# A change to a kernel

A Trainium2 kernel in Tile. Each change is traced through the code before it is run; then its result is given, and at the end why.

## The inputs

From the reference program:

~~~python
kernel_name = 'mk_conv_preact_d4_conv_nhwc16_321fe6'
~~~

The reference program's inputs, by name, type and shape:

~~~text
x: float32 [1024, 16, 16, 16]
L0_conv_core0: float32 [1, 16, 16, 16]
L0_conv_core1: float32 [16, 16, 16, 16]
L0_conv_core2: float32 [16, 16, 16, 1]
L1_conv_conv1_w: float32 [16, 1, 3, 3]
L1_conv_conv1_b: float32 [16]
L1_conv_conv2_w: float32 [16, 1, 3, 3]
L1_conv_conv2_b: float32 [16]
L1_conv_fc0_w: float32 [128, 48]
L1_conv_fc0_b: float32 [128]
L1_conv_fc1_w: float32 [16, 128]
L1_conv_fc1_b: float32 [16]
L2_conv_filters: float32 [3, 3, 16, 16]
L2_conv_bias: float32 [16]
L3_conv_conv1_w: float32 [16, 1, 3, 3]
L3_conv_conv1_b: float32 [16]
L3_conv_conv2_w: float32 [16, 1, 3, 3]
L3_conv_conv2_b: float32 [16]
L3_conv_fc0_w: float32 [128, 48]
L3_conv_fc0_b: float32 [128]
L3_conv_fc1_w: float32 [16, 128]
L3_conv_fc1_b: float32 [16]
~~~

## The kernel

This version passes the check below. Parts that the changes do not touch are left out, as marked.

~~~python
from collections import defaultdict
from contextlib import ExitStack
import concourse.bass as bass
import concourse.tile as tile
from concourse import mybir
from concourse._compat import with_exitstack
from concourse.masks import make_identity
F32 = mybir.dt.float32
BF16 = mybir.dt.bfloat16
AF = mybir.ActivationFunctionType
ALU = mybir.AluOpType
AX = mybir.AxisListType
ENG = mybir.EngineType
ORDERED = {ENG.PE, ENG.DVE, ENG.Activation, ENG.Pool, ENG.SP}
PSUM = bass.MemoryType.PSUM
B, S, C = 1024, 16, 16
P = 128
NB = 512
NCH = B // NB
NL = 32
HID = 128
GN_EPS = 1e-5
ALIVE = 0.1
TERMS = [
# ... lines 25 to 34 left out
XPATS = [(0, 1), (2, None), (None, 0), (1, 2)]
# ... lines 36 to 45 left out
    tiles = defaultdict(lambda: [None, None])
# ... lines 47 to 50 left out
TRIPLES = [
# ... lines 52 to 56 left out
NSLOT = 24
def triple(wo):
    k, w = divmod(3 * wo, S)
    if w >= S - 2:
        n = 2 if w == S - 1 else 3
        return n, 12 + 3 * n
    return w % 2, 6 * k + 3 * (w % 2)
def channel(q, k, g):
    return 12 * q + 3 * ((k - g) % 4) + k
@with_exitstack
def conv_preact_kernel(ctx: ExitStack, tc: tile.TileContext, a: dict, out: bass.AP):
    nc = tc.nc
    V, A, G, T = nc.vector, nc.scalar, nc.gpsimd, nc.tensor
    ctx.enter_context(tc.manual_schedule(engines=ORDERED))
    const = ctx.enter_context(tc.tile_pool(name="const", bufs=1))
    big = ctx.enter_context(tc.tile_pool(name="big", bufs=1))
    dram = ctx.enter_context(tc.tile_pool(name="dram", bufs=1, space=bass.MemoryType.DRAM))
    XN = [big.tile([P, NL, NB], F32, tag=f"xn{i}", name=f"xn{i}") for i in range(2)]
    xf = [
        [dram.tile([8, 4, P, NB], F32, tag=f"xf{l}_{n}", name=f"xf{l}_{n}") for n in range(NCH)]
        for l in range(5)
    ]
    xf[3] = xf[2]
    xr = [dram.tile([2, S, P, NB], F32, tag=f"xr{n}", name=f"xr{n}") for n in range(NCH)]
    pool = {}
    def stage(es, sb, ps):
        for key, sizes, kw in (("sb", sb, {}), ("ps", ps, {"space": PSUM})):
            p = es.enter_context(
                tc.tile_pool(name=f"{key}{len(pool)}", bufs=1, reuse_waits="tile", **kw)
            )
            pool[key] = p, sizes
        pool[len(pool)] = None
    def work(shape, tag, name, dt=F32):
        p, sizes = pool["sb"]
        return p.tile(shape, dt, tag=tag, name=name, bufs=sizes[tag])
    either = [0]
    def bank(shape, tag, name):
        p, sizes = pool["ps"]
        if tag == "mw":
            either[0] ^= 1
            tag = "mw"[either[0]]
        return p.tile(shape, F32, tag=tag, name=name, bufs=sizes[tag])
    def psum(shape, name):
        return bank(shape, shared[0], name)
    flip, on_vector, shared = [0], [False], ["m"]
    def evac(dst, src):
        flip[0] ^= 1
        if flip[0] and not on_vector[0]:
            A.copy(dst, src)
        else:
            V.tensor_copy(dst, src)
    ident = const.tile([P, P], F32, tag="ident", name="ident")
    make_identity(nc, ident)
    def cst(name, shape, dt=F32):
        return const.tile(shape, dt, tag=name, name=name)
# ... lines 112 to 159 left out
    def nca_weights(pre, room):
        L = {}
        fz = dram.tile([3, S + 2, HID], F32, tag=pre + "fz", name=pre + "fz")
        L["wy"] = wy = dram.tile([3, 4, 2, S, NSLOT, HID], F32, tag=pre + "wy", name=pre + "wy")
        L["pack"] = dram.tile([P, 833], F32, tag=pre + "pk", name=pre + "pk")
        flat = room.rearrange("p n b -> p (n b)")
        def tmp(rows, line, lo, n):
            return flat[0:rows, NB * line + lo : NB * line + lo + n]
        fc0n, fc1n = tmp(HID, 0, 0, 48), tmp(16, 0, 64, HID)
        ones, cb, b0 = tmp(16, 0, 192, 48), tmp(48, 0, 240, 1), tmp(HID, 0, 241, 1)
# ... lines 170 to 210 left out
        def dense0():
            pt = psum([16, 3, HID], pre + "pt")
            for s in range(3):
                T.transpose(pt[:, s], fc0n[:, 16 * s : 16 * s + 16], ident)
            evac(fc0t, pt.rearrange("p s k -> p (s k)"))
            G.dma_start(
                fz[:, 1 : S + 1].rearrange("s h k -> h s k"), fc0t.rearrange("p (s k) -> p s k", s=3)
            )
            G.dma_start(fz[:, 0], zero[0:3])
            G.dma_start(fz[:, S + 1], zero[0:3])
        def bias_lines():
            pf = psum([48, 3 * HID], pre + "pf")
            T.matmul(pf, ones, fc0t, start=True, stop=True)
            V.tensor_scalar(fcb, pf, cb, None, ALU.mult)
        def bias_rows():
            pb = psum([HID, 256], pre + "pb")
            for s in range(3):
                T.matmul(
                    pb, fcb[:, HID * s : HID * s + HID], ind[:, s], start=s == 0, stop=s == 2
                )
            V.tensor_scalar(pk[:, 513:769], pb, b0, None, ALU.add)
        def dense1():
            pt = psum([P, 16], pre + "pt1")
            T.transpose(pt, fc1n, ident[0:16, 0:16])
            V.memset(pk[:, 769:833], 0.0)
            for par in range(2):
                evac(pk[:, 769 + 48 * par : 785 + 48 * par], pt)
        def xpats():
            xw = pk[:, 0:512].rearrange("p (n k) -> p n k", n=4)
            for n, pat in enumerate(XPATS):
                for v, s in enumerate(pat):
                    if s is not None:
                        G.dma_start(xw[16 * v : 16 * v + 16, n], fz[s, 1 : S + 1])
            for g in range(1, 4):
                G.dma_start(pk[32 * g : 32 * g + 32, 0:513], pk[0:32, 0:513])
            G.dma_start(L["pack"], pk)
# ... lines 247 to 280 left out
        def slots(n, i):
            return [6 * k + 3 * n + i for k in range(3)] if n < 2 else [12 + 3 * n + i]
        turn = [0]
# ... lines 284 to 299 left out
                def make(f=f, e=e):
                    pe = [bank([P, NB], "w", pre + "pe") for _ in range(2)]
                    for g in range(4):
                        rows = slice(64 * (g // 2), 64 * (g // 2) + 36)
                        T.matmul(
                            pe[g % 2][rows], tp[32 * g : 32 * g + 9, n, f], fs[32 * g : 32 * g + 9],
                            start=True, stop=True,
                        )
                    for g in range(4):
                        rows = slice(64 * (g // 2), 64 * (g // 2) + 36)
                        A.copy(e[rows, NB * (g % 2) : NB * (g % 2) + NB], pe[g % 2][rows])
                def send(e=e, uses=uses):
                    for k, s, v in uses:
                        for hh in range(2):
                            r0 = 64 * hh + 12 * k
                            G.dma_start(
                                wy.rearrange("q g v h s k -> v s (q g) h k")[
                                    v, s, :, 8 * hh : 8 * hh + 8
                                ],
                                e[r0 : r0 + 12].rearrange("p (h k) -> p h k", h=8),
                            )
                steps += [make, send]
            return steps
        steps = [inputs, dense0, bias_lines, bias_rows, dense1, taps, order, xpats]
# ... lines 324 to 355 left out
        def spread():
            for y in range(3):
                V.tensor_copy(fw[:, y], fn[:, y].rearrange("p (w v) o -> p w o v", v=2))
            for wh in range(2):
                V.tensor_copy(hw[:, wh, :, :, 1 - wh], hn[:, wh])
        return spread
    g_dram = dram.tile([2, 4, 2, 2 * S, S, P], F32, tag="g_dram", name="g_dram")
    c_dram = dram.tile([2, 16, 512], F32, tag="c_dram", name="c_dram")
    m_dram = dram.tile([16, P, 2, NB], F32, tag="m_dram", name="m_dram")
    PRODUCTS = [
# ... lines 366 to 373 left out
    MIXED = [(4, 2, 3, 1), (5, 0, 1, 1), (6, 0, 3, 1), (2, 2, 0, -1), (1, 1, 3, -1)]
    def part_tile(p):
        flat = XN[p % 2].rearrange("p n b -> p (n b)")
        x = flat[:, 0:8192].rearrange("p (b t n i) -> p b t n i", b=2, t=4, n=2)
        e = flat[:, 8192:14336].rearrange("p (k t i) -> p k t i", k=3, t=4)
        return x, e
# ... lines 380 to 412 left out
        def sums():
            c = c0.rearrange("p (b s t) o -> p s b (t o)", b=2, s=2)
            for a2 in range(2):
                G.memset(ra[a2], 0.0)
                G.tensor_copy(ra[a2][:, :, a2], c)
                G.dma_start(c_dram[a2], ra[a2].rearrange("p s m b f -> p (s m b f)"))
            st0["R"] = work([P, 2, 256], "R", "R")
            for g in range(4):
                G.dma_start(
                    st0["R"][32 * g : 32 * g + 32].rearrange("p s f -> p (s f)"),
                    c_dram.rearrange("a k f -> (a k) f"),
                )
# ... lines 425 to 451 left out
        def all_gs(ih, tag):
            return [
                (1, lambda h=h, o=o: gs(h, ih, o, 4, tag)) for h in range(2) for o in range(2) for _ in range(2)
            ]
        return [cores, sums] + all_gs(0, "w"), all_gs(1, "mw")
    def line_sum(parts, name, own, dear=False):
        st = {}
        def first():
            if own:
                st["t"], st["q"] = parts[0](), parts[1]()
                return add(1)()
            st["t"] = work([P, 2, NB], "t4", name)
            V.tensor_tensor(st["t"], parts[0](), parts[1](), ALU.add)
        def add(i):
            def go():
                x = st["q"] if own else parts[i]()
                if own and not dear and i + 1 < len(parts):
                    st["q"] = parts[i + 1]()
                V.tensor_tensor(st["t"], st["t"], x, ALU.add)
                if own and dear and i + 1 < len(parts):
                    st["q"] = parts[i + 1]()
            return go
        def last():
            st["s"] = work([P, NB], "s", name + "s")
            V.tensor_tensor(st["s"], st["t"][:, 0], st["t"][:, 1], ALU.add)
        x = 1.2 if dear else 0.0
        return st, [(1.2 + 2 * x, first)] + [(1.2 + x, add(i)) for i in range(2, len(parts))] + [(0.8, last)]
    def squares(X, l0, n, on_act):
        def piece(l):
            def go():
                q = work([P, 2, NB], "t4", "sq")
                if on_act:
                    A.activation(q, X[:, l : l + 2], AF.Square)
                else:
                    V.tensor_tensor(q, X[:, l : l + 2], X[:, l : l + 2], ALU.mult)
                return q
            return go
        return [piece(l) for l in range(l0, l0 + n, 2)]
    def each(X, l0, n, m, op):
        def piece(l):
            def go():
                part = X[:, l : l + 2]
                V.tensor_tensor(part, part, m().unsqueeze(1).broadcast_to([P, 2, NB]), op)
            return (1.2, go)
        return [piece(l) for l in range(l0, l0 + n, 2)]
    def by_rows(steps):
        return [steps[8 * wh + h] for h in range(8) for wh in range(2)]
    def held(st, q=0):
        def copy():
            st["m", q] = work([P, NB], "s", "m")
            A.copy(st["m", q], st["p"])
        return (0, copy)
    def woven(steps, *more):
        out = []
        for i, step in enumerate(steps):
            out.append(step)
            out += [(0, x) if callable(x) else x for n, x in more if n == i + 1]
        return out
    def rstd(st, rows=slice(0, P)):
        def root():
            st["t"] = work([P, NB], "s", "t")
            A.activation(st["t"][rows], st["ve"][rows], AF.Sqrt)
        def newton():
            ve, t = st["ve"][rows], st["t"][rows]
            st["r"] = work([P, NB], "n", "r")
            r = st["r"][rows]
            V.reciprocal(r, t)
            V.tensor_tensor(t, r, r, ALU.mult)
            V.tensor_tensor(t, t, ve, ALU.mult)
            V.tensor_scalar(t, t, -0.5, 1.5, ALU.mult, ALU.add)
            V.tensor_tensor(r, r, t, ALU.mult)
        return [2, root, 3, (6, newton)]
    def norm_lines(X, on_act=True):
        parts = [lambda l=l: X[:, l : l + 2] for l in range(0, NL, 2)]
        s1, steps = line_sum(parts, "s1", False)
        s2, more = line_sum(squares(X, 0, NL, on_act), "s2", True, not on_act)
        st = {}
        def mean():
            st["p"] = psum([P, NB], "pmean")
            T.matmul(st["p"], gm_wc, s1["s"], start=True, stop=True)
        def var():
            st["v"] = psum([P, NB], "pvar")
            T.matmul(st["v"], gm_wc, s2["s"], start=True, stop=True)
        def keep():
            st["ve"] = work([P, NB], "n", "ve")
            V.tensor_scalar(st["ve"], st["v"], GN_EPS, None, ALU.add)
        steps = steps + [5, mean, 2, held(st), 2] + each(X, 0, NL, lambda: st["m", 0], ALU.subtract)
        steps += more + [5, var, 2, keep] + rstd(st)
        return steps + by_rows(each(X, 0, NL, lambda: st["r"], ALU.mult))
    def parts_cw(X, on_act):
        st = {}
        N = defaultdict(list)
        for q in range(4):
            l0 = 8 * q
            parts = [lambda l=l: X[:, l : l + 2] for l in range(l0, l0 + 8, 2)]
            s1, more1 = line_sum(parts, "s1", False)
            s2, more2 = line_sum(squares(X, l0, 8, on_act), "s2", True, not on_act)
            N["sums"].append(more1)
            N["sq"].append(each(X, l0, 8, lambda q=q: st["m", q], ALU.subtract) + more2)
            rows = slice(32 * q, 32 * q + 32)
            def mean_q(s1=s1):
                st["p"] = psum([P, NB], "pmean")
                T.matmul(st["p"], gm_cw, s1["s"], start=True, stop=True)
            def var_q(rows=rows, s2=s2):
                st["v"] = psum([P, NB], "pvar")
                T.matmul(
                    st["v"][rows], gv_cw.rearrange("p f j -> p (f j)"), s2["s"],
                    start=True, stop=True,
                )
            def keep_q(rows=rows):
                if "ve" not in st:
                    st["ve"] = work([P, NB], "n", "ve")
                V.tensor_scalar(st["ve"][rows], st["v"][rows], GN_EPS, None, ALU.add)
            def spread_q(rows=rows):
                st["p"] = psum([P, NB], "pr")
                T.matmul(st["p"], sel[rows], st["r"][rows], start=True, stop=True)
# ... lines 568 to 574 left out
    def alone(N, q):
        return (
            N["sums"][q] + [3, N["mean"][q], 1, N["held"][q], 1] + N["sq"][q]
            + [3, N["var"][q], 1, N["keep"][q]]
        )
    def norm_cw(X, on_act):
        st, N = parts_cw(X, on_act)
        sums, sq, hold = N["sums"], N["sq"], N["held"]
        mean, var, keep, spread = N["mean"], N["var"], N["keep"], N["spread"]
        steps = sums[0] + woven(sums[1], (2, mean[0]), (3, hold[0])) + [1] + sq[0]
        for q in (1, 2):
            steps += woven(
                sums[q + 1], (1, var[q - 1]), (3, keep[q - 1]), (3, mean[q]), (4, hold[q])
            ) + [2] + sq[q][:4]
            if q == 1:
                steps += sq[q][4:]
        steps += woven(sq[2][4:], (2, mean[3]), (3, hold[3]))
        steps += woven(sq[3], (2, var[2]), (4, keep[2])) + [5, var[3], 2, keep[3]]
        return steps + rstd(st) + [4] + scaled(N, range(4))
    def scaled(N, qs):
        steps = [N["spread"][qs[0]], 2, N["held"][qs[0]], 2]
        for q in qs:
            mul = N["mul"][q]
            if q < qs[-1]:
                mul = woven(mul, (2, N["spread"][q + 1]), (3, N["held"][q + 1]))
            steps += mul
        return steps
    def load_wc(X, src):
        return [
            lambda wh=wh, h=h: nc.sync.dma_start(X[:, 16 * wh + h : 16 * wh + h + 2], rows_wc(src, wh, h, 2))
            for wh in range(2)
            for h in range(0, S, 2)
        ]
    def load_cw(X, src):
        return [
            lambda q=q, w=w: nc.sync.dma_start(
                X[:, 8 * q + w : 8 * q + w + 2], src[w : w + 2, q].rearrange("w p b -> p w b")
            )
            for q in range(4)
            for w in range(0, 8, 2)
        ]
    def tile_cw(t, i):
        return t[i % 8, i // 8]
    def rows_wc(t, wh, h, n=1):
        t = t[4 * wh : 4 * wh + 4].rearrange("w q (c h) b -> (w q c) h b", h=S)
        return t[:, h : h + n]
    def rows_in(t, w):
        return t[w // 2].rearrange("q (c v h) b -> v (q c) h b", v=2, h=S)[w % 2]
    def input_steps(n, tag, lag, queue):
        st = {}
        slots = XN[1].rearrange("p n b -> p (n b)").rearrange("p (s f) -> p s f", s=8)
        X, E = part_tile(0)
        def load(half, bg):
            b0 = n * NB + bg * P
            queue.dma_start(
                slots[:, 4 * half + bg],
                a["x"][b0 : b0 + P, 8 * half : 8 * half + 8].rearrange("b h w c -> b (h w c)"),
            )
        def stats(half, bg):
            if half == 0 and bg == 0:
                st["b"] = work([P, NB], "s", "bn")[:, 0:384].rearrange(
                    "p (g k f e) -> p g k f e", g=4, k=8, f=2
                )
            x = slots[:, 4 * half + bg].rearrange("p (q g i) -> p q g i", g=8, i=2)
            for g in range(8):
                V.bn_stats(st["b"][:, bg, g, half], x[:, :, g])
        def turn(h, wh):
            pt = bank([P, 4, P], tag[0], "ptin")
            for bg in range(4):
                x = slots[:, 4 * (h // 8) + bg].rearrange("p (h w f) -> p h w f", h=8, w=2)
                T.transpose(pt[:, bg], x[:, h % 8, wh], ident)
            pt = pt.rearrange("p g b -> p (g b)")
            if wh == 0 and h % 8 < 4:
                A.copy(X[:, h // 8, h % 4, 1], pt)
                if h % 4 == 3:
                    G.dma_start(
                        xr[n][0, h - 3 : h + 1].rearrange("h p b -> p h b"), X[:, h // 8, :, 1]
                    )
                return
            if h % 2 == 0:
                st["l"] = work([P, 2, NB], "t4", "lines")
            A.copy(st["l"][:, h % 2], pt)
            if h % 2 == 1:
                G.dma_start(
                    xr[n][wh, h - 1 : h + 1].rearrange("h p b -> p h b"), st["l"]
                )
        def small():
            t = work([P, NB], "n", "small")
            st["mv"] = t[:, 0:64].rearrange("p (g k e) -> p g k e", g=4, k=8)
            st["ve"], st["t"], st["r"] = (
                t[:, 64 + 32 * j : 96 + 32 * j].rearrange("p (g k) -> p g k", g=4) for j in range(3)
            )
            for bg in range(4):
                for g in range(8):
                    V.bn_aggr(st["mv"][:, bg, g], st["b"][:, bg, g])
            V.tensor_scalar(st["ve"], st["mv"][:, :, :, 1], GN_EPS, None, ALU.add)
            A.activation(st["t"], st["ve"], AF.Sqrt)
        def newton():
            ve, t, r = st["ve"], st["t"], st["r"]
            V.reciprocal(r, t)
            V.tensor_tensor(t, r, r, ALU.mult)
            V.tensor_tensor(t, t, ve, ALU.mult)
            V.tensor_scalar(t, t, -0.5, 1.5, ALU.mult, ALU.add)
            V.tensor_tensor(r, r, t, ALU.mult)
        def widen(k):
            st["e", k] = e = work([P, NB], "s", "wide").rearrange("p (g f) -> p g f", g=4)
            src = st["mv"][:, :, :, 0] if k == 0 else st["r"]
            for bg in range(4):
                V.tensor_copy(
                    e[:, bg].rearrange("p (w g i) -> p w g i", w=8, i=2),
                    src[:, bg].unsqueeze(1).unsqueeze(3).broadcast_to([P, 8, 8, 2]),
                )
        def spread(k):
            pt = bank([P, 4, P], tag[0], "ptmr")
            for bg in range(4):
                T.transpose(pt[:, bg], st["e", k][:, bg], ident)
            A.copy(mr[:, k, n], pt.rearrange("p g b -> p (g b)"))
        loads = [lambda half=half, bg=bg: load(half, bg) for half in range(2) for bg in range(4)]
        stat = [[(2.6, lambda half=half, bg=bg: stats(half, bg)) for bg in range(4)] for half in range(2)]
        lines = [
            [(1, lambda h=h, wh=wh: turn(h, wh)) for wh in range(2) for h in range(8 * half, 8 * half + 8)]
            for half in range(2)
        ]
# ... lines 698 to 700 left out
    def normed(p, n, src=None):
        X, E = part_tile(p)
        def op(b, t, k):
            x = X[:, b, t : t + 2, n]
            y = x if k or src is None else X[:, b, t : t + 2, src]
            m = mr[:, k, n].unsqueeze(1).broadcast_to([P, 2, NB])
            V.tensor_tensor(x, y, m, ALU.mult if k else ALU.subtract)
        return [(1.2, lambda b=b, t=t, k=k: op(b, t, k)) for b in range(2) for t in (0, 2) for k in range(2)]
    def combined(p, first):
        X, E = part_tile(p)
        def op(t, k):
            h = slice(t, t + 2)
            x = {(b, n): X[:, b, h, n] for b in range(2) for n in range(2)}
            e = [E[:, j, h] for j in range(3)]
            out, y, z, f = [
                (x[1, 0], x[1, 0], x[0, 0], ALU.subtract),
                (e[0], x[0, 0], x[1, 1], ALU.add),
                (e[2], x[1, 0], e[0], ALU.add),
                (e[1], x[0, 0], x[0, 1], ALU.add),
                (x[0, 1], x[0, 1], x[1, 1], ALU.subtract),
            ][k]
            V.tensor_tensor(out, y, z, f)
# ... lines 723 to 725 left out
    def load_part(p):
        X, E = part_tile(p)
        return [
            lambda n=n, b=b: nc.sync.dma_start(
                X[:, b, :, n],
                xr[n][p // 2, 8 * b + 4 * (p % 2) : 8 * b + 4 * (p % 2) + 4].rearrange("h p b -> p h b"),
            )
            for n in range(2)
            for b in range(2)
        ]
    def part_steps(p):
        steps = load_part(p) + [10] + normed(p, 0) + normed(p, 1)
        return steps + combined(p, True) + combined(p, False)
    def output_steps(n):
        steps = []
        lines = xf[4][n].rearrange("w q (c v h) b -> h (q c v) w b", v=2, h=S)
        def load(h, st):
            st["x"] = work([P, 8, P], "xs", "xs")
            for g in range(4):
                nc.sync.dma_start(st["x"][32 * g : 32 * g + 32], lines[h][:, :, P * g : P * g + P])
        def turn(h, st):
            st["o"] = work([P, 4, S, S], "xo", "xo")
            x = st["x"].rearrange("p w (j f) -> p f w j", f=4)
            for f in range(4):
                V.transpose(
                    st["o"][:, f].rearrange("p (w v) c -> p w c v", v=2), x[:, f]
                )
        def store(h, st):
            nc.sync.dma_start(
                out[n * NB : n * NB + NB, h].rearrange("(p f) w c -> p f (w c)", f=4),
                st["o"].rearrange("p f w c -> p f (w c)"),
            )
        sts = [{} for _ in range(S)]
        steps += [lambda: load(0, sts[0]), 4]
        for h in range(S):
            if h + 1 < S:
                steps.append((0, lambda h=h: load(h + 1, sts[h + 1])))
            steps += [lambda h=h: turn(h, sts[h]), (0, lambda h=h: store(h, sts[h]))]
        return steps
    st0 = {}
    def layer_train():
        st = st0
        phases = [(0, 0, 2), (0, 2, 7), (1, 0, 7), (2, 0, 7), (3, 0, 7)]
        units = [(ph, q, w) for ph in range(5) for q in range(4) for w in range(4)]
        def gload(u):
            if u >= len(units):
                return
            ph, q, w = units[u]
            st["g", u] = work([P, 2, P], "gq", "gq")
            for r in range(4):
                nc.sync.dma_start(
                    st["g", u][32 * r : 32 * r + 32],
                    g_dram[phases[ph][0] // 2, w, :, :, 4 * q + r].rearrange("v k f -> k v f"),
                )
        def build(u):
            if u >= len(units):
                return
            p, m0, m1 = phases[units[u][0]]
            w = st["w", u] = work([P, 7, 4, P], "w", "w")
            k0 = 2 if m1 == 2 else 0
            pw = [bank([P, 2, 16 - 4 * k0, S], "w", "pw") for _ in range(4)]
            for v in range(2):
                for r in range(4):
                    rows = slice(32 * r, 32 * r + 32)
                    T.matmul(
                        pw[r][:, v], st["g", u][rows, v], st["R"][rows, p % 2, 64 * k0 : 256],
                        start=True, stop=True,
                    )
            for r in range(4):
                A.copy(
                    w[:, k0:4, :, 32 * r : 32 * r + 32].rearrange("p k t (v o) -> p v (k t) o", v=2),
                    pw[r],
                )
        def mix(u, i):
            if u >= len(units):
                return
            k, x, y, sign = MIXED[i]
            m0, m1 = phases[units[u][0]][1:]
            if k in [x[0] for x in PRODUCTS[m0:m1]]:
                w = st["w", u]
                V.tensor_tensor(w[:, k], w[:, x], w[:, y], ALU.add if sign > 0 else ALU.subtract)
        def tiles(t, q, w):
            return t[w : w + 5 : 4, q].rearrange("w p b -> p w b")
        def place(u, n):
            ph, q, w = units[u]
            if ph == 4 and n == 0:
                return XN[0][:, 8 * q + w : 8 * q + w + 5 : 4]
            return st["r", u][:, :, n]
        def fetch(u):
            if u >= len(units):
                return
            ph, q, w = units[u]
            st["r", u] = work([P, 2, 2, NB], "r", "r0")
            if ph == 1:
                for (a2, n), j in (((1, 1), 0), ((0, 0), 1)):
                    nc.sync.dma_start(st["r", u][:, a2, n], m_dram[4 * q + w, :, j])
            for n in range(2) if ph > 1 else ():
                nc.sync.dma_start(place(u, n), tiles(xf[1][n], q, w))
        def residual(u):
            ph, q, w = units[u]
            x = st["x"] = work([P, 2, NB], "t4", "res0")
            for c in range(4):
                for v in range(2):
                    r0 = 32 * c + 16 * v
                    l0 = 16 * (2 * w + v) + 4 * q + c
                    nc.sync.dma_start(
                        x[r0 : r0 + 16], xr[ph - 2][:, :, l0].rearrange("a h b -> h a b")
                    )
        def store(u):
            ph, q, w = units[u]
            if ph == 0:
                nc.sync.dma_start(m_dram[4 * q + w], st["r", u][:, 0])
                return
            for n in range(2):
                nc.sync.dma_start(tiles(xf[1][n], q, w), place(u, n))
        def pieces(u, k):
            ph, q, w = units[u]
            p, m0, m1 = phases[ph]
            matrix, what, goes = PRODUCTS[m0 + k]
            late = 2 * (m1 - m0) - 1 if ph == 3 and q == w == 3 else 0
            mid = m1 - m0
            def go(t0):
                X, E = part_tile(p)
# ... lines 849 to 854 left out
                if at == 0:
                    build(u + 1)
                if at == 1 and u > 0:
                    store(u - 1)
                if at == mid:
                    gload(u + 2)
# ... lines 861 to 863 left out
                if at == (late or mid):
                    fetch(u + 1)
                if at == 3 and ph in (2, 3):
                    residual(u)
                if t0 == 2:
                    gather(u, k, po, goes)
                if u == len(units) - 1 and at == 2 * mid - 1:
                    store(u)
            return [lambda: go(0), lambda: go(2)]
        def gather(u, k, po, goes):
# ... lines 874 to 877 left out
            r = {(a2, n): place(u, n)[:, a2] for a2 in range(2) for n in range(2)}
            if ph == 1 and k == 0:
                V.tensor_tensor(r[1, 0], r[1, 1], r[0, 0], ALU.add)
            for at, sign in goes.items():
                if ph == 1 and at == (0, 1) and k == 0:
                    A.copy(r[at], po)
                elif ph == 1 and at == (1, 1) and k == 1:
                    V.tensor_tensor(r[at], po, r[at], ALU.subtract)
                else:
                    V.tensor_tensor(r[at], r[at], po, ALU.add if sign > 0 else ALU.subtract)
            if k == 4 and ph in (2, 3):
                V.tensor_tensor(place(u, ph - 2), place(u, ph - 2), st["x"], ALU.add)
        def start():
            gload(0)
            gload(1)
            build(0)
            for i in range(5):
                mix(0, i)
            fetch(0)
        steps = []
# ... lines 898 to 900 left out
        return start, steps
    conv = dict(
        fw=convw[:, 0:384].rearrange("p (y m) -> p y m", y=3),
        hw=convw[:, 384:512].rearrange("p (n e m) -> p n e m", n=2, e=2),
    )
    def layer_conv(X, n, other):
        st = {}
        pending = []
        def start():
            for copy in halo(0):
                copy()
        def halo(k):
            steps = []
            def begin():
                st["h", k] = work([P, 2, 2, NB], "hx", "hx")
                if k == 0:
                    G.memset(st["h", k][0:32, :, 0], 0.0)
            def copy(b, wh):
                ls = [l for l in (4 * k - 1 + b, 4 * k + 1 + b) if 0 <= l < S]
                at = (ls[0] - (4 * k - 1 + b)) // 2
                l0 = 16 * (1 - wh) + ls[0]
                A.copy(
                    st["h", k][32 * b : 32 * b + 32, wh, at : at + len(ls)],
                    X[96 * wh : 96 * wh + 32, l0 : l0 + 2 * len(ls) - 1 : 2],
                )
            def piece(b, wh):
                return lambda: ((b, wh) == (0, 0) and begin(), copy(b, wh))
            return [piece(b, wh) for b in range(4) for wh in range(2)]
        def inner(h, y):
            for wh in range(2):
                T.matmul(
                    st["po", h][wh], conv["fw"][:, y], X[:, 16 * wh + h + y - 1],
                    start=y == max(0, 1 - h), stop=y == min(2, S - h),
                )
        def across(h):
            rows = slice(0, 96 if h >= S - 2 else P)
            for wh in range(2):
                cols = slice(0, 32) if wh else slice(96, 128)
                T.matmul(
                    st["po", h][wh][cols], conv["hw"][rows, wh, h % 2],
                    st["h", h // 4][rows, wh, h // 2 % 2], start=False, stop=False,
                )
        def first(h):
            if h % 4 == 0 and h + 4 < S:
                pending.extend(halo(h // 4 + 1))
            st["po", h] = [bank([P, NB], "o", "po2") for _ in range(2)]
            inner(h, max(0, 1 - h))
            if h % 2 == 0 and h > 0:
                finish(h - 2)
        def middle(h):
            inner(h, 1)
            if h % 2 == 0 and h > 0:
                finish(h - 1)
        def last(h):
            inner(h, min(2, S - h))
            if h == S - 1:
                finish(h - 1)
                finish(h)
        def step(*fs):
            def go():
                for f in fs:
                    f()
                if pending:
                    pending.pop(0)()
            return go
        def finish(h):
            if h == 0:
                G.tensor_copy(come, other[0:1, NL - 1, 0:1])
            for wh in range(2):
                r = work([P, NB], "r", "conv")
                A.activation(r, st["po", h][wh], AF.Identity, bias=b2)
                G.dma_start(rows_wc(xf[2][n], wh, h), r.unsqueeze(1), accum_op=ALU.add)
        steps = []
        for h in range(0, S, 2):
            for j in (h, h + 1):
                steps.append(step(lambda j=j: first(j)))
                if 0 < j < S - 1:
                    steps.append(step(lambda j=j: middle(j)))
            steps += [
                step(lambda h=h: across(h), lambda h=h: across(h + 1)),
                step(lambda h=h: last(h)), step(lambda h=h: last(h + 1)),
            ]
        return start, steps
    def layer_nca(X, n, l, L, xo=None):
        st = {}
        quads = [(q, w2, v) for q in range(4) for w2 in range(8) for v in range(2)]
        AHEAD, FAR = 2, 3
        BANKS, SKEW = 6, (0, 1, 2, 1)
        def rows_of(q, w2, v):
            return [16 * (4 * q + j) + 2 * w2 + v for j in range(4)]
        def weights(m):
            if m >= len(quads):
                return
            q, w2, v = quads[m]
            slot = triple(2 * w2 + v)[1]
            if q > 0:
                st["wq", m] = work([P, 3, HID], "wq", "wq")
                nc.sync.dma_start(
                    st["wq", m],
                    L["wy"][q - 1].rearrange("g v h s k -> (g v h) s k")[:, slot : slot + 3],
                )
        def lines(m):
            if m >= len(quads) or triple(2 * quads[m][1] + quads[m][2])[0] < 2:
                return
            nx = st["nx", m] = work([P, 2, NB], "nx", "nx")
            for r in rows_of(*quads[m]):
                tiles = row_tiles(r)
                g = tiles[0][0] % 4
                over = [t[0] % C for t in tiles if t[0] % 4 != g]
                c, n1 = over[0], len(over)
                nc.sync.dma_start(
                    nx[32 * g : 32 * g + 32, 0:n1],
                    X[32 * (c % 4) : 32 * (c % 4) + 32, 8 * (c // 4) : 8 * (c // 4) + n1],
                )
        def fetch(i):
            r = st["r", *divmod(i, 8)] = work([P, NB], "r", "res1")
            nc.sync.dma_start(r, tile_cw(xf[l][n], i))
        def start():
            if n == 0 or l == 3:
                work([P, NB], "hid", "hid")
            st["m"] = work([P, 8, NB], "mask", "mask", BF16)
            for m in range(AHEAD):
                weights(m)
            for m in range(FAR):
                lines(m)
        def fc1(q, w2, v, hid):
            if v == 0:
                st["po"] = bank([P, NB], "o", "po1")
                if q > 0:
                    fetch(8 * q + w2)
            po = st["po"]
            for j in range(4):
                T.matmul(
                    po[32 * j : 32 * j + 32], nca["w1"][:, v], hid[j], start=v == 0, stop=v == 1
                )
            if v == 1:
                finish(q, w2, po)
        def finish(q, w2, po):
# ... lines 1039 to 1044 left out
            if q > 0:
                residual(q, w2)
                return
            ws = range(w2 - 1 if w2 else 0, 8 if w2 == 7 else w2)
            def masked():
                for w in ws:
                    mask(w)
                    residual(0, w)
            for w in ws:
                fetch(w)
            after(3, masked)
        def flags(w2):
            f = st["f", w2] = work([P, NB], "f", "flags", BF16)
            V.tensor_scalar(f[96:128], X[96:128, w2], ALIVE, None, ALU.is_gt)
        def mask(w2):
            m = st["m"][:, w2]
            cnt = []
            for rg in (slice(96, 128), slice(64, 96)):
                pc = bank([P, NB], "h", "pcnt")
                ds = [d for d in range(3) if 0 <= w2 + d - 1 < 8]
                for d in ds:
                    T.matmul(
                        pc, alive_w[rg, d].rearrange("p c v h -> p (c v h)"),
                        st["f", w2 + d - 1][rg], start=d == ds[0], stop=d == ds[-1],
                    )
                cnt.append(pc)
            V.tensor_scalar(m, cnt[0], 0.5, None, ALU.is_gt)
            V.scalar_tensor_tensor(m, cnt[1], 0.5, m, ALU.is_gt, ALU.mult)
        def residual(q, w2):
            u, r = st["u", q, w2], st["r", q, w2]
            by = V if (q, w2) == (3, 7) else G
            by.tensor_tensor(u, u, st["m"][:, w2], ALU.mult)
            by.tensor_tensor(r, r, u, ALU.add)
            if xo is None:
                after(7, lambda: nc.sync.dma_start(tile_cw(xf[l + 1][n], 8 * q + w2), r))
            else:
                after(8, lambda: turn(q, w2, r))
        def turn(q, w2, r):
            pt = psum([P, 4, 4, 2, S], "ptx")
            for bg in range(4):
                T.transpose(
                    pt[:, bg].rearrange("p c v h -> p (c v h)"), r[:, bg * P : bg * P + P], ident
                )
            for v in range(2):
                evac(
                    xo[:, :, :, 2 * w2 + v, 4 * q : 4 * q + 4].rearrange("p g h c -> p g c h"),
                    pt[:, :, :, v],
                )
        later = []
        def after(n, fn):
            later.append((st["slot"] + n, fn))
        def plan():
            todo = [[] for _ in range(4)]
            for m, quad in enumerate(quads):
                for j, r in enumerate(rows_of(*quad)):
                    todo[row_tiles(r)[0][0] % 4].append((m, j, row_tiles(r)))
            left, ready = [4] * len(quads), [0.0] * len(quads)
            now, evacs, free_at, t, begun, f = [None] * 4, 0.0, [], 0, 0, 0
            while f < len(quads):
                if left[f] == 0 and ready[f] <= t:
                    yield f
                    f, t = f + 1, t + 1
                    continue
                free_at = [b for b in free_at if b > t]
                out = []
                for g in range(4):
                    if now[g] is None and todo[g] and begun >= SKEW[g] and todo[g][0][0] <= f + 2:
                        if len(free_at) + sum(x is not None for x in now) < BANKS:
                            now[g] = [*todo[g].pop(0), 0]
                    if now[g] is not None:
                        m, j, tiles, k = now[g]
                        out.append((m, j, k))
                        now[g][3] += 1
                        if k == len(tiles) - 1:
                            evacs = max(evacs, t + 1.15) + 0.75
# ... lines 1120 to 1123 left out
        def step(slot):
            def go():
                t = st["slot"]
                if isinstance(slot, int):
                    q, w2, v = quads[slot]
                    fc1(q, w2, v, [st["hid", slot, j] for j in range(4)])
                else:
# ... lines 1131 to 1138 left out
        def tile_of_row(m, j, k):
            q, w2, v = quads[m]
            r = rows_of(q, w2, v)[j]
            tiles = row_tiles(r)
            if k == 0:
                if st.setdefault("begun", -1) < m:
                    st["begun"] = m
                    weights(m + AHEAD)
                    lines(m + FAR)
                    if v == 0 and q == 0:
                        flags(w2)
                st["ph", m, j] = bank([P, NB], "h", "ph")
# ... lines 1151 to 1156 left out
            else:
                w = st["wq", m][rg, TRIPLES[triple(2 * w2 + v)[0]].index(pat)]
            x = X[rg, 8 * (ch % C // 4) + pair] if ch % 4 == g else st["nx", m][rg, pair]
            T.matmul(ph, w, x, start=k == 0, stop=k == len(tiles) - 1)
            if k == len(tiles) - 1:
                h = st["hid", m, j] = work([P, NB], "hid", "hid")
                A.activation(h, ph, AF.Relu, bias=nca["bt"][:, r : r + 1])
        def rest():
            while later:
                step([])()
        st["slot"] = 0
        return start, [step(slot) for slot in plan()] + [rest]
    def run(layer, us, loads, *spans, by=0.0):
        start, main = layer
        start()
        loads, done = list(loads), 0
        todo = []
        for bg, lo, hi in spans:
            bg = [b if isinstance(b, tuple) else (1, b) if callable(b) else (b, None) for b in bg]
            idle = sum(b[0] for b in bg if b[1] is None) / (us * (hi - lo))
            less = min(1.0, 0.7 / idle) if idle else 1.0
            weight = sum(b[0] for b in bg if b[1] is not None)
            at = lo
            for cost, step in bg:
                if step is None:
                    at += cost * less / us
                else:
                    todo.append((at, step))
                    at += (hi - lo) * (1 - idle * less) * cost / weight
        todo.sort(key=lambda x: x[0])
        for i, step in enumerate(main):
            step()
            part = (i + 1) / len(main)
            while done < len(loads) and done < len(loads) * part / (by or 1e-9):
                loads[done]()
                done += 1
            while todo and (todo[0][0] < part or i == len(main) - 1):
                todo.pop(0)[1]()
    def put(L):
        return lambda: nc.sync.dma_start(pack, L["pack"])
    X0, X1 = XN
    gn = dict(t4=3, s=3, n=2)
    def steps_of(*more):
        return (lambda: None), [x for m in more for x in m]
    def now(steps):
        for step in steps:
            step = step[1] if isinstance(step, tuple) else step
            if callable(step):
                step()
    def beside(xs, ys):
        pause = [(2.6, t) for t in (12, 8, 1, 1, 6, 14, 10, 18)] + [(1.6, 1)] * (len(xs) - 8)
        return [z for x, y, (s, t) in zip(xs, ys, pause) for z in (x, s, y, s, t)]
    L1, make1 = nca_weights("L1_conv_", X1[:, 0:16])
    L3, make3 = nca_weights("L3_conv_", X1[:, 16:32])
    with ExitStack() as es:
        stage(es, dict(gn, w=2, r=2, gq=2, R=1), dict(o=3, w=4, m=1))
        setup, later = train_setup(XN[0].rearrange("p n b -> p (n b)")[:, 8192:14336])
        tag = ["w"]
        loads, stat, lines, tail = input_steps(0, tag, 0, nc.sync)
        now(loads)
        A.activation(work([P, NB], "n", "warm")[:, 0:1], ident[:, 0:1], AF.Sqrt)
        now(setup[:1])
        now(stat[0] + stat[1] + lines[0][:4] + setup[1:] + tail[:1] + lines[1][:4] + tail[1:] + lines[0][4:10])
# ... lines 1220 to 1234 left out
        for i in (2, 3):
# ... lines 1236 to 1238 left out
            )
        nst, N = parts_cw(X0, True)
        for q in range(4):
            bg = alone(N, q - 1) if q else [0.0]
            if q == 3:
                bg = bg + rstd(nst, slice(0, 96)) + [3] + scaled(N, range(3))
            run(
                steps_of(phases[4][56 * q : 56 * q + 56]), 104, [put(L1)] if q == 3 else (),
                (bg, 0.08, 0.95),
            )
    nst.clear()
    last = alone(N, 3) + rstd(nst, slice(96, 128)) + [3] + scaled(N, [3])
    nca_sb = dict(t4=2, s=3, n=2, wq=5, mask=1, f=5, hid=8, u=2, r=4, nx=1)
    nca_ps = dict(h=6, o=2)
    conv_sb, conv_ps = dict(gn, s=3, r=12, hx=3), dict(o=6, m=2)
    on_vector[0] = True
    with ExitStack() as es:
        shared[0] = "o"
        stage(es, nca_sb, nca_ps)
        run(
            layer_nca(X0, 0, 1, L1), 250, load_cw(X1, xf[1][1]), (last, 0.0, 0.18),
            (norm_cw(X1, False), 0.21, 1.0), by=0.3,
        )
        run(
            layer_nca(X1, 1, 1, L1), 245, load_wc(X0, xf[2][0]), (norm_lines(X0, False), 0.2, 1.0), by=0.3
        )
    with ExitStack() as es:
        shared[0] = "m"
        stage(es, conv_sb, conv_ps)
        run(layer_conv(X0, 0, X1), 108, load_wc(X1, xf[2][1]), (norm_lines(X1), 0.09, 1.04), by=0.07)
        run(
            layer_conv(X1, 1, X0), 108, load_cw(X0, xf[3][0]) + [put(L3)], (norm_cw(X0, True), 0.09, 1.06), by=0.07
        )
    with ExitStack() as es:
        shared[0] = "o"
        stage(es, nca_sb, nca_ps)
        run(layer_nca(X0, 0, 3, L3), 245, load_cw(X1, xf[3][1]), (norm_cw(X1, False), 0.2, 1.0), by=0.3)
    with ExitStack() as es:
        stage(es, dict(nca_sb, xs=2, xo=2), nca_ps)
        xo = X0.rearrange("p n b -> p (n b)").rearrange("p (g h w c) -> p g h w c", g=4, h=S, w=S)
        run(layer_nca(X1, 1, 3, L3, xo), 280, (), (output_steps(0), 0.0, 1.0))
        for h in range(0, S, 8):
            for g in range(4):
                b0 = NB + g * P
                nc.sync.dma_start(
                    out[b0 : b0 + P, h : h + 8].rearrange("b h w c -> b (h w c)"),
                    xo[:, g, h : h + 8].rearrange("p h w c -> p (h w c)"),
                )
_INS = ["x", "L0_conv_core0", "L0_conv_core1", "L0_conv_core2"]
for _l in ("L1_conv_", "L3_conv_"):
    _INS += [_l + n for n in ("conv1_w", "conv1_b", "conv2_w", "conv2_b", "fc0_w", "fc0_b", "fc1_w", "fc1_b")]
_INS += ["L2_conv_filters", "L2_conv_bias"]
def kernel(**inputs):
    import numpy as _np
    import concourse.bacc as _bacc
    from concourse.bass_utils import run_bass_kernel_spmd as _run
    nc = _bacc.Bacc("TRN2", target_bir_lowering=False, num_devices=1)
    arrays, args = {}, {}
    for name in _INS:
        v = _np.ascontiguousarray(inputs[name])
        arrays[f"in_{name}_dram"] = v
        args[name] = nc.dram_tensor(
            f"in_{name}_dram", v.shape, mybir.dt.from_np(v.dtype), kind="ExternalInput"
        ).ap()
    out = nc.dram_tensor("out_0_dram", (B, S, S, C), F32, kind="ExternalOutput").ap()
    with tile.TileContext(nc) as tc:
        conv_preact_kernel(tc, args, out)
    r = _run(nc, [arrays], core_ids=[0])
    return r.results[0]["out_0_dram"]
~~~

## The check

Each version is built for the chip and then run in the instruction-level simulator with its race detector on. The run must end, and the outputs must be finite and agree with the reference within bounds. A version can fail by a data race, a semaphore race, a deadlock, NaN or inf, wrong values, a read of memory that it has not written, or a refusal by the build. The simulator fills memory that was never written with NaN and refuses most reads of bytes that still belong to an earlier tile. Tile gives a tile its slot at its first write; tiles of one tag take their slots in the order in which the code first writes them, while other ready work may be reordered; a deadlock over slots is found when the kernel is built. The race detector takes semaphore waits and drains, with what follows from them, as order. Queue order serves between TensorE's matmuls and transposes, except in the row-tile case below; on another engine it does not order a compute instruction's write after an earlier compute instruction's read, whatever the distance. It also counts as data races, when nothing orders them, two engines on one PSUM bank and 32-partition quadrant, reads included; two matmuls from different row tiles of one tiling mode into one bank and quadrant; and two Pool instructions in which different Q7 cores both read or both write the same 16 partitions, the cores being counted from each operand's start partition. A wait on an engine's compute instruction covers its earlier compute instructions. Most reads of SBUF or PSUM bytes last written under another tensor's name are refused, padding included.

## Change 1, to the kernel above

~~~diff
--- before.py
+++ after.py
@@ -983,8 +983,12 @@
         return start, steps
     def layer_nca(X, n, l, L, xo=None):
         st = {}
-        quads = [(q, w2, v) for q in range(4) for w2 in range(8) for v in range(2)]
-        AHEAD, FAR = 2, 3
+        tiles_in_order = [(q, w2) for q in range(4) for w2 in range(8)]
+        if xo is not None:
+            tiles_in_order = tiles_in_order[:8] + [(q, w2) for w2 in range(8) for q in (1, 2, 3)]
+        quads = [(q, w2, v) for q, w2 in tiles_in_order for v in range(2)]
+        AHEAD, FAR = 2, 3 if xo is None else 2
+        BLOCKS = 6
         BANKS, SKEW = 6, (0, 1, 2, 1)
         def rows_of(q, w2, v):
             return [16 * (4 * q + j) + 2 * w2 + v for j in range(4)]
@@ -1075,15 +1079,34 @@
             by = V if (q, w2) == (3, 7) else G
             by.tensor_tensor(u, u, st["m"][:, w2], ALU.mult)
             by.tensor_tensor(r, r, u, ALU.add)
-            if xo is None:
-                after(7, lambda: nc.sync.dma_start(tile_cw(xf[l + 1][n], 8 * q + w2), r))
-            else:
+            if xo is not None and w2 >= BLOCKS:
                 after(8, lambda: turn(q, w2, r))
+                return
+            after(7, lambda: nc.sync.dma_start(tile_cw(xf[l + 1][n], 8 * q + w2), r))
+            if xo is not None and q == 3:
+                for k in range(2):
+                    after(16 + k, lambda k=k: bring(w2, k))
+                    after(27 + 2 * k, lambda k=k: turn_blocks(w2, k))
+        def bring(w2, k):
+            x = st["xs", w2, k] = work([P, 8, P], "xs", "xt")
+            src = xf[l + 1][n][w2].rearrange("q (c v h) b -> (q c v) h b", v=2, h=S)
+            for g in range(4):
+                nc.sync.dma_start(
+                    x[32 * g : 32 * g + 32], src[:, 8 * k : 8 * k + 8, P * g : P * g + P]
+                )
+        def turn_blocks(w2, k):
+            x = st["xs", w2, k].rearrange("p h (j f) -> p f h j", f=4)
+            for f in range(4):
+                V.transpose(
+                    xo[:, f, 8 * k : 8 * k + 8, 2 * w2 : 2 * w2 + 2].rearrange("p h v c -> p h c v"),
+                    x[:, f],
+                )
         def turn(q, w2, r):
             pt = psum([P, 4, 4, 2, S], "ptx")
-            for bg in range(4):
+            for f in range(4):
                 T.transpose(
-                    pt[:, bg].rearrange("p c v h -> p (c v h)"), r[:, bg * P : bg * P + P], ident
+                    pt[:, f].rearrange("p c v h -> p (c v h)"),
+                    r.rearrange("p (j f) -> p f j", f=4)[:, f], ident,
                 )
             for v in range(2):
                 evac(
@@ -1274,15 +1297,14 @@
         stage(es, nca_sb, nca_ps)
         run(layer_nca(X0, 0, 3, L3), 245, load_cw(X1, xf[3][1]), (norm_cw(X1, False), 0.2, 1.0), by=0.3)
     with ExitStack() as es:
-        stage(es, dict(nca_sb, xs=2, xo=2), nca_ps)
-        xo = X0.rearrange("p n b -> p (n b)").rearrange("p (g h w c) -> p g h w c", g=4, h=S, w=S)
+        stage(es, dict(nca_sb, nx=2, xs=2, xo=1), nca_ps)
+        xo = X0.rearrange("p n b -> p (n b)").rearrange("p (f h w c) -> p f h w c", f=4, h=S, w=S)
         run(layer_nca(X1, 1, 3, L3, xo), 280, (), (output_steps(0), 0.0, 1.0))
         for h in range(0, S, 8):
-            for g in range(4):
-                b0 = NB + g * P
+            for f in range(4):
                 nc.sync.dma_start(
-                    out[b0 : b0 + P, h : h + 8].rearrange("b h w c -> b (h w c)"),
-                    xo[:, g, h : h + 8].rearrange("p h w c -> p (h w c)"),
+                    out[NB : 2 * NB, h : h + 8].rearrange("(p f) h w c -> f p (h w c)", f=4)[f],
+                    xo[:, f, h : h + 8].rearrange("p h w c -> p (h w c)"),
                 )
 _INS = ["x", "L0_conv_core0", "L0_conv_core1", "L0_conv_core2"]
 for _l in ("L1_conv_", "L3_conv_"):
~~~

### Trace

1. The diff, in order.
   - `tiles_in_order`/`quads`: for the last layer the order becomes eight tiles of q=0, then q=1,2,3 for each `w2`. `FAR` falls from 3 to 2 there, and `BLOCKS = 6` is new.
   - `residual`: only `w2 >= 6` still uses the PE `turn`. Others store `r` to `xf[5-1][1]`, and q=3 schedules `bring` (slots +16, +17) and `turn_blocks` (+27, +29).
   - `bring`: an SP DMA into a `[P, 8, P]` tile of tag `xs`. `turn_blocks`: `V.transpose` from it into `xo`.
   - `turn`: takes batch elements with stride 4 instead of blocks.
   - Last stage: `nx=2` (was 1), `xs=2` as before, tag `xo` from 2 to 1. The final stores use the `(p f)` batch mapping.

2. Space: `nx` grows by 2·512·4 = 4096 bytes per partition, and tag `xo` shrinks by 4·16·16·4 = 4096 bytes. `xs` is unchanged at 2·4096. The stage total does not move.

3. Is the new batch mapping consistent? `turn` puts batch element 4j+f on partition j at `xo[:, f]`. `turn_blocks` splits b as `(j f)` within `P*g`. Each 32×32 block has 32 rows (c v) and 32 columns j, so partition 32g+j receives batch 128g+4j+f = 4(32g+j)+f. The final store's `"(p f) h w c -> f p (h w c)"` names that same element.

4. Does `bring` read the row it wants? `tile_cw(t, i)` gives `t[i % 8, i // 8]`, so with i = 8q+w2 the tile is `t[w2, q]`, and `bring` reads `xf[l+1][n][w2]` over all q. The q=3 tile is the last for that `w2` in the new order, and its store is queued at +7, ahead of the bring at +16. Tile tracks the DRAM read after write. Partition of the source is (c v h), split by `"q (c v h) b -> (q c v) h b"`: 4·4·2 = 32 rows, right for a 32-partition DMA.

5. `xo` in X0: its last readers were layer 3, n=0, in the earlier stage. The w columns written by `turn_blocks` (0 to 11) and by `turn` (12 to 15) are disjoint and cover 16. `V.transpose` has SBUF operands and a 32×32 block form, so it is legal.

6. `nx`: do six consecutive quads of w2=7 fit two slots? `lines(m + 2)` is issued when quad m begins. Its slot is that of quad m, whose PE readers need `wq` and `nx` already issued. The passing stage prefetched three ahead with one slot. `row_tiles`, `step`, `finish` and part of `tile_of_row` are left out, but the printed requests show no SP item behind `lines(m + 2)` that quad m's own operands need.

7. Now tag `xs`, which has two writers for the first time: `output_steps(0)` and `bring`. How does `run` place the background? Plain callables cost 1, `(0, ...)` cost 0. `todo.append((at, step))` comes before `at` advances. So `load(1)`, `turn(0)` share a position, then `store(0)`, `load(2)`, `turn(1)` share the next. Group j is `store(j-1)`, `load(j+1)`, `turn(j)` for the middle trips. Between two groups the state is:
   - xs(j): its reader is already issued, slot A.
   - xs(j+1): loaded, its reader `turn(j+1)` not yet issued, slot B.
   - the only `xo`-tag slot holds o(j), and `store(j)` is not yet issued.

8. What happens when `bring` enters this gap? `bring(w2, 0)` at +16 takes A. `bring(w2, 1)` at +17 needs a second slot. B is freed only by `turn(j+1)`. A is freed by `turn_blocks(w2, 0)` at +27. SP is in `ORDERED`, so this DMA sits at the head of SP until one is freed.

9. Can one be freed? If group j+1 comes before +27, the V order is `turn(j+1)`, then `turn_blocks(w2, 0)`. `turn(j+1)` writes a fresh tile of tag `xo`, with `xo=1`, so it needs o(j) released. The release is `store(j)`, which is `nc.sync.dma_start` and is issued behind `bring(w2, 1)` on SP. The cycle is: SP `bring(w2, 1)` → V `turn(j+1)` or anything after it → SP `store(j)` → SP `bring(w2, 1)`. Whichever of A or B the pool picks, it is closed. With two `xo` slots `turn(j+1)` could have used the slot of o(j-1), whose store is already issued.

10. If no group falls between +17 and +27, `turn_blocks(w2, 0)` is next on V and could free A, should the pool allow that slot. So does some group fall in that interval? Groups are 0.986/17 = 0.058 of the main steps apart: weight is 1+16 = 17, idle is 4/280. `plan` is partly left out, so the slot total is estimated: 64 quads over 280 us, at about 0.86 us a slot (a four-pass fp32 matmul of 512 columns, an assumption consistent with the 0.75-slot evacuation of about 0.65 us), gives near 325 slots. A quad is about 5 slots and groups are about 19 apart.

11. Six windows by hand. The q=3 tile of w2 has index 10+3·w2, so residuals fall near slot 112 + 30·w2.
   - w2=0: window 129 to 139; groups near 118, 137, 155. Group 137 is inside.
   - w2=2: window 189 to 199; group near 193 is inside.
   - w2=5: window near 279 to 289; group near 287 is inside.
   The window is about 10 of every 19 slots, and its phase moves by about 11 each time: 0, 11, 4, 15, 7, 18. These phases are spread so that an error in the estimated total shifts which window is hit, without plausibly making all six miss. A shorter plan brings groups closer together and makes a hit likelier.

12. If a group falls exactly between +16 and +17, `store(j)` is ahead of `load(j+2)` on SP, so that single case need not close. It does not protect the other windows.

13. Weighing: layout, space, coverage of `xo` and DRAM order hold. The fault met first is the slot cycle between tag `xs` (two slots, now shared) and tag `xo` (one slot), with SP and V both in program order. It does not depend on run time timing, and a cycle over slots is found at the build. What remains uncertain is the exact slot placement from the partly hidden `plan`. The forecast is a deadlock.

Verdict before the run: it deadlocks (chance of passing: 13 in 100).

### Result

The version deadlocked.

~~~text
DeadlockException: Deadlock detected!
Tile xt_16708 (needed by I-16709, InstDMACopy from kernel.py::1094) is waiting for a slot of tag 'xs' of pool 'sb6' (bufs=2); all of that tag's slots are held by xs_16635, xt_16692.
Tile xo_16789 (needed by I-16790, InstStreamTranspose from kernel.py::750) is waiting for a slot of tag 'xo' (without tag= or offset=, a tile's tag is its name) of pool 'sb6' (bufs=1); all of that tag's slots are held by xo_16640.
If the tiles on a line above must be live at the same time, raise bufs= for their tag or give some of them another tag.
  line 1326, in kernel: with tile.TileContext(nc) as tc:
~~~

## Trying a fix

Steps 8 and 9 found it: `xt_16708` is `bring(w2, 1)`, blocked while `xs_16635` and the first half `xt_16692` hold tag `xs`; `xo_16789` is the next output `turn`, blocked by `xo_16640`. Bringing half 1 only after `turn_blocks(w2, 0)` needs no extra slot.

~~~diff
--- before.py
+++ after.py
@@ -1086,6 +1086,6 @@
             if xo is not None and q == 3:
                 for k in range(2):
-                    after(16 + k, lambda k=k: bring(w2, k))
-                    after(27 + 2 * k, lambda k=k: turn_blocks(w2, k))
+                    after(16 + 9 * k, lambda k=k: bring(w2, k))
+                    after(24 + 9 * k, lambda k=k: turn_blocks(w2, k))
         def bring(w2, k):
             x = st["xs", w2, k] = work([P, 8, P], "xs", "xt")
~~~

The order becomes bring 0 at +16, its transposes at +24, bring 1 at +25, its transposes at +33. At most one `xs` slot is then the brings', and each `store` precedes the `load` that waits. The next row should begin its bring near +46, so rows stay apart, and space is unchanged. The remaining risk is `lines(m + 2)` for `w2=7` blocking a `store` on SP while `xo=1` stalls V. Chance of passing: 70 in 100.

The patched version passed the check.

The run confirms that the build no longer deadlocks and that the outputs agree; the patched version was not run on a chip. It cures the fault and gives up holding both halves of a row in SBUF at once. The forecast's "`lines(m + 2)` for `w2=7`" is false: `triple(14)` and `triple(15)` give n below 2, so `lines` returns early there. The gap to the next row's bring is an estimate, resting on the left-out part of `plan`. The lines of `step` that run what `after` queues are left out too, so that the call at +24 is made before the one at +25 is read from the slot numbers.

## Why change 1 failed

Both `ENG.SP` and `ENG.DVE` are in `ORDERED`, so a slot request that finds all of its tag's slots held must not stand ahead of the instruction that the release of each of them depends on. The rule comes from the code and the message. Before the change only `output_steps` used tag `xs`, and the second `xo` slot let `turn(j+1)` run before `store(j)` was issued.

On a chip. The build stops while the instructions are being ordered, so no program exists and nothing reaches a chip.

The trace in hindsight. Step 9 decided it, and its cycle matches both lines of the message.

Step 6 reaches a sound conclusion from a false premise: it asks whether "six consecutive quads of w2=7 fit two slots", but those quads take no `nx` tile. `triple(14)` has w=10 and `triple(15)` has w=13, both under 14. `nx` serves only wo=5 (`w2=2`, v=1) and wo=10 (`w2=5`, v=0): for q=1 to 3, every second one of the six quads of those rows. The step's "Its slot is that of quad m" is false as well: where quads m and m+2 both take a tile, the two requests are consecutive, so with two slots the second takes the slot of the `nx` tile before quad m's.

Steps 10 and 11 rested on the partly left-out `plan` and a guessed 325 slots. The spacing, 0.058 of the steps, recounts correctly; the 19 slots rest on that guess. The failing build shows that some window was hit, but not which. The patched version does not depend on missing the windows: a group may fall anywhere between `bring` and `turn_blocks`.

To carry over. When a new user joins a tag that a software-pipelined background loop already uses, or that loop's output tag loses a slot, list what the loop holds between its groups, and check on each in-order queue that the instruction freeing every requested slot does not depend on anything behind the request.
